# A change to a kernel

A Trainium2 kernel in raw Bass. Each change is traced through the code before it is run; then its result is given, and at the end why.

## The inputs

The reference program's inputs, by name, type and shape:

~~~text
x: float32 [32, 128, 256]
ctx_1024: float32 [32, 128, 256]
g_xattn: float32 [1]
g_ffn: float32 [1]
L0_xattn_Wi: float32 [256, 256]
L0_xattn_bi: float32 [256]
L0_xattn_Wg: float32 [256, 256]
L0_xattn_bg: float32 [256]
L0_xattn_A: float32 [256, 256]
L0_xattn_Bm: float32 [256, 256]
L0_xattn_Wo: float32 [256, 256]
L0_xattn_bo: float32 [256]
L0_xattn_decay: float32 [1, 16, 1]
L0_ffn_w_shared_in: float32 [256, 512]
L0_ffn_w_shared_out: float32 [256, 256]
L0_ffn_w1_shared: float32 [256, 512]
L0_ffn_w2: float32 [8, 256, 256]
L0_ffn_w_gate: float32 [256, 8]
L0_ffn_gate_bias: float32 [8]
~~~

## The kernel

This version passes the check below. Parts that the changes do not touch are left out, as marked.

~~~python
from contextlib import ExitStack
import concourse.bass as bass
from concourse import mybir
F32 = mybir.dt.float32
F32R = mybir.dt.float32r
F16 = mybir.dt.float16
U32 = mybir.dt.uint32
I32 = mybir.dt.int32
ALU = mybir.AluOpType
ACT = mybir.ActivationFunctionType
AX_X = mybir.AxisListType.X
P = 128
B, S, D = 32, 128, 256
# ... lines 14 to 21 left out
TILES = S // STEPS
EPS = 1e-5
WARMUP = 6
PSCALE = 256.0
# ... lines 26 to 52 left out
def gated_layer(nc, x, ctx_in, g_xattn, g_ffn, Wi, bi, Wg, bg, A, Bm, Wo, bo, decay,
                w_shared_in, w_shared_out, w1_shared, w2, w_gate, gate_bias, out):
    with ExitStack() as stack:
# ... lines 56 to 80 left out
        split["w2"] = (sb("w2_hi", [P, KC, E, D], F16), sb("w2_lo", [P, KC, E, D], F16))
# ... lines 82 to 88 left out
        scale = sb("scale", [P, 6])
# ... lines 90 to 96 left out
        out_un = sb("out_un", [P, 2])
# ... lines 98 to 130 left out
        x1 = two("x1", [P, HALVES, D])
# ... lines 132 to 140 left out
        acc = [raw_sq[n] for n in ("Wi", "Wg", "Bm", "A")] + [WgT, BmT, raw_sq["Wo"], raw_sq["so"]] + raw_w2
# ... lines 142 to 155 left out
        near, rounded, needed, upto, before = (sb(n, [P, E]) for n in ("near", "rounded", "needed", "upto", "before"))
# ... lines 157 to 183 left out
        ld = sb("ld", [P, HALVES, E])
        lt = sb("lt", [P, HALVES, E])
# ... lines 186 to 195 left out
        bank = [stack.enter_context(nc.psum_tensor(f"bank{n}", [P, 512], F32)) for n in range(6)]
# ... lines 197 to 203 left out
        setup_pe = sem("setup_pe")
# ... lines 205 to 210 left out
        w2_lo = sem("w2_lo")
# ... lines 212 to 241 left out
        duo_done, y_ready = sem("duo_done"), sem("y_ready")
# ... lines 243 to 245 left out
        top_ready, ld_ready, lt_ready = sem("top_ready"), sem("ld_ready"), sem("lt_ready")
        numden, rden_ready, ex_ready, esum_ready, rsum_ready, rsg_ready = (
# ... lines 248 to 250 left out
        so_done, acc_ready = sem("so_done"), sem("acc_ready")
        pair_done = [sem(f"pair_done{k}") for k in range(E)]
        pair_half = sem("pair_half")
        pair_used = [sem(f"pair_used{k}") for k in range(E)]
        BIASES = 16 * 2
        SMALL = 16 * 4
        B_WO, B_SO, B_INP, B_GATE, B_T2, B_LG, B_COUNT = 4, 0, 2, 3, 0, 3, 1
# ... lines 258 to 262 left out
        def flat(t3):
            return t3.rearrange("p a b -> p (a b)")
# ... lines 265 to 273 left out
        class Static:
            static = True
            def n(self, m):
                return m + 1
# ... lines 278 to 283 left out
            def nth(self, m):
                return m - DENSE + 1
            def pairs(self, m, n):
                return E * (m - DENSE) + n + 1
            def context(self, m):
                return 16 * BLOCKS * (m // 2 + 1)
            def has(self, m):
                return 0 <= m < TILES
            def tile(self, m):
                return m
        LAST = TILES + 3
        def run(eng, iteration):
            for i in range(1, LAST):
# ... lines 297 to 314 stand in the diff
            return flat(rec[1][:, :, :])
        def duo_chunk(n):
            q = next(q for q in range(len(CHUNKS)) if n < duos_before(q + 1))
            j = n - duos_before(q)
            return q, j, min(2, blocks_of(q) - 2 * j)
        def evacuated(i, slot):
            return max(n for at, ns in DUOS.items() if at <= (i, slot) for n in ns) + 1
        first = Static()
        block = stack.enter_context(nc.Block())
        @block.sync
        def _(sp):
# ... lines 326 to 375 left out
            def store_y(n):
# ... lines 377 to 380 left out
                sp.wait_ge(y_ready, n + 1)
# ... lines 382 to 389 left out
            def store_out(t):
                sp.wait_ge(combined, t + 1)
                sp.dma_start(o_tiles[t], acc[t][:, :, :].rearrange("p s d -> p (s d)")).then_inc(out_done[t % 2], 16)
            def iteration(i, k):
# ... lines 394 to 407 left out
                for t in sum((COMBINE.get((i - 1, slot), ()) for slot in range(STEPS)), ()):
                    store_out(t)
                for slot in range(STEPS):
                    for n in DUOS.get((i, slot), ()):
# ... lines 412 to 418 left out
                if k.dense(i - 3):
                    sp.wait_ge(pair_used[E - 1], k.nth(i - 3))
                    sp.dma_start(o_tiles[i - 3], acc[i - 3][:, :, :].rearrange("p s d -> p (s d)")).then_inc(out_done[(i - 3) % 2], 16)
# ... lines 422 to 425 left out
        def _(pe):
# ... lines 427 to 477 left out
            def pair(n, m):
                q, s = n // 2, n % 2
                last = token_product(pair_bank(n, m)[:, :],
                                     lambda part, kc: split["w2"][part][:, kc, 2 * q:2 * q + 2, :].rearrange("p e c -> p (e c)"),
                                     hid_s[m % 2], s, True)
                last.then_inc(pair_done[n], 1)
# ... lines 484 to 530 left out
            def x1_transposed(c, k):
                if not k.has(c):
                    return
                if k.has(c - 1):
                    pe.wait_ge(acc_ready, k.n(c - 1))
# ... lines 536 to 549 left out
            def gate_product(a, k):
# ... lines 551 to 556 left out
                if (a - 1, 1) in DUOS:
                    pe.wait_ge(y_ready, evacuated(a - 1, 1))
                feature_product(bank[B_GATE], "gate", ret_s[a % 2], True).then_inc(gate_done, 1)
            def addend_bm(a, k):
                if not k.has(a):
                    return
                pe.wait_ge(bias_in, k.n(a))
                rec_flat = flat(rec[a % 2][:, :, :])
                feature_product(rec_flat, "bm", ret_s[a % 2], False).then_inc(bm_done, 1)
# ... lines 566 to 580 left out
            transposed(bank[3], raw_sq["Wi"]).then_inc(setup_pe, 1)
            pe.wait_ge(load["Wg"], 16)
            transposed(bank[4], raw_sq["Wg"]).then_inc(setup_pe, 1)
            pe.wait_ge(load["Bm"], 16)
            transposed(bank[5], raw_sq["Bm"]).then_inc(setup_pe, 1)
            x_transposed(0, first)
            pe.wait_ge(setup_act, 3)
            composed(flat(rec[1][:, :, :]), WgT).then_inc(setup_pe, 1)
# ... lines 589 to 598 left out
            last.then_inc(setup_pe, 1)
# ... lines 600 to 602 left out
            transposed(bank[5], raw_sq["A"]).then_inc(setup_pe, 1)
            composed(flat(rec[1][:, :, :]), BmT).then_inc(setup_pe, 1)
# ... lines 605 to 611 left out
            last.then_inc(setup_pe, 1)
            pe.wait_ge(setup_act, 6)
            pe.wait_ge(setup_dve, 7)
            addend_bm(0, first)
# ... lines 616 to 623 left out
            addend_bm(1, first)
# ... lines 625 to 647 left out
            def duos_at(i, slot):
                for n in DUOS.get((i, slot), ()):
                    if n == 0:
                        pe.wait_ge(w2_lo, E)
                    if (i, slot) == (TILES, 0):
                        pe.wait_ge(st_ready, STEPS * TILES)
                    elif (i, slot) == (TILES, 1) and n % 2:
                        pe.wait_ge(lg_ready, first.n(TILES - 2))
                    elif (i, slot) in ((TILES, 4), (TILES, 5)):
                        pe.wait_ge(y_ready, n)
                    elif (i, slot) == (TILES + 1, 0):
                        if n % 2:
                            pe.wait_ge(lg_ready, first.n(TILES - 1))
                        else:
                            pe.wait_ge(pair_used[3], first.nth(TILES - 2))
                    elif i >= TILES:
                        pe.wait_ge(y_ready, n - 1)
                    elif slot == 0:
                        if (i - 1, 5) in DUOS:
                            pe.wait_ge(y_ready, evacuated(i - 1, 5))
                    elif slot == 1:
# ... lines 669 to 675 stand in the diff
                    elif slot == 2:
                        if (i - 1, 5) in DUOS:
                            pe.wait_ge(y_ready, evacuated(i - 1, 5))
                    elif slot == 3:
                        pe.wait_ge(x1_ready, i)
                    else:
                        pe.wait_ge(y_ready, evacuated(i, 2))
                    duo(n, duo_bank(n, i, slot))
            def iteration(i, k):
                a, c, d, e, f = i + 1, i - 1, i - 2, i - 3, i + 2
# ... lines 686 to 691 left out
                duos_at(i, 0)
# ... lines 693 to 696 left out
                if e == TILES - 3:
                    pe.wait_ge(pair_used[1], k.nth(e))
                    pair(5, e)
# ... lines 700 to 711 left out
                duos_at(i, 1)
                recurrence(i, 2, k)
                inp_product(a, k)
                if e == TILES - 3:
                    pe.wait_ge(pair_used[2], k.nth(e))
                    pair(6, e)
                duos_at(i, 2)
                recurrence(i, 3, k)
                if k.has(d):
                    if d == 0:
                        pe.wait_ge(so_split, 1)
                    pe.wait_ge(sil_w_ready, k.n(d))
                    pe.wait_ge(hs_hi, k.n(d))
                    pe.wait_ge(hs_lo, k.n(d))
                    for s in range(HALVES):
                        last = token_product(bank[B_SO][:, s * D:(s + 1) * D],
                                             lambda part, kc: split["so"][part][:, kc, :], hs_s, s, s == 0)
                    last.then_inc(so_done, 1)
                duos_at(i, 3)
                if e == TILES - 3:
                    pe.wait_ge(pair_used[4], k.nth(e))
# ... lines 733 to 760 stand in the diff
                    pe.wait_ge(y_ready, evacuated(TILES, 2))
                    pair(3, d)
                if d == TILES - 1:
                    pe.wait_ge(pair_used[6], k.nth(d - 1))
                    pair(2, d)
                    pe.wait_ge(pair_used[7], k.nth(d - 1))
                    pair(3, d)
                recurrence(i, 6, k)
                x_transposed(f, k)
                addend_a(a, k)
                if k.has(c):
                    pe.wait_ge(xn2_hi, k.n(c))
                    pe.wait_ge(xn2_lo, k.n(c))
                    if c == 0:
# ... lines 775 to 784 stand in the diff
                    pe.wait_ge(pair_used[0], k.nth(d))
                    pair(5, d)
                if d == TILES - 1:
                    pe.wait_ge(hid_ready, k.n(d))
                    pair(4, d)
                    pe.wait_ge(acc_ready, k.n(d))
                    pair(5, d)
                recurrence(i, 7, k)
                if k.has(c):
                    for q in range(len(CHUNKS)):
# ... lines 795 to 804 left out
                        pe.wait_ge(gt_ready, k.n(a))
                    else:
                        pe.wait_ge(lg_ready, k.n(d))
                    if c >= TILES - 2:
                        pe.wait_ge(y_ready, evacuated(i, 5))
                    for s in range(HALVES):
                        for kc in range(KC):
                            for v in xn2_s[c % 2]:
                                last = pe.matmul(bank[B_LG][:, s * 2 * E:(s + 1) * 2 * E], v[:, kc, s * P:(s + 1) * P],
# ... lines 814 to 819 stand in the diff
                    pe.wait_ge(pair_used[2], k.nth(d))
                    pair(7, d)
                if d == TILES - 1:
                    pe.wait_ge(y_ready, len(AT))
                    pair(6, d)
                    pair(7, d)
            run(pe, iteration)
        @block.scalar
        def _(act):
            def tanh_step(i, t, k):
                if k.has(i):
# ... lines 831 to 833 left out
                    act.activation(step_of(state[i % 2], t), step_of(rec[i % 2], t), ACT.Tanh,
                                   scale=1.0 / PSCALE).then_inc(st_ready, 1)
# ... lines 836 to 856 left out
            def wo_preset(c, k):
# ... lines 858 to 864 left out
                if (c, 3) in DUOS:
                    act.wait_ge(y_ready, evacuated(c, 3))
                if c == TILES - 1:
                    act.wait_ge(pair_used[3], k.nth(TILES - 3))
# ... lines 869 to 887 left out
            def gate_tanh(a, k):
# ... lines 889 to 893 left out
                for kc in range(KC):
                    last = act.activation(gt[a % 2][:, kc, :], bank[B_GATE][:, kc * TOK:(kc + 1) * TOK],
                                          ACT.Tanh, bias=half_gate_bias[:, kc:kc + 1], scale=0.5)
                last.then_inc(gt_ready, 1)
            def x_normalised(f, k):
# ... lines 899 to 903 left out
                for s in range(HALVES):
                    last = act.activation(xn1[f % 2][:, s, :], x_sb[f % 2][:, s * D:(s + 1) * D], ACT.Identity,
                                          bias=nr1[f % 2][:, s:s + 1], scale=rs1[f % 2][:, s:s + 1])
                last.then_inc(xn1_ready, 1)
            def x1_normalised(c, k):
                if not k.has(c):
                    return
                act.wait_ge(ln2_shift, k.n(c))
                if k.has(c - 1):
                    act.wait_ge(t2_done, k.n(c - 1))
                for s in range(HALVES):
# ... lines 915 to 920 stand in the diff
                act.mul(raw_w2[e][:, :, :], raw_w2[e][:, :, :], scale[:, W2:W2 + 1]).then_inc(scaled, 1)
                act.wait_ge(scaled, e + 4)
                act.copy(split["w2"][0][:, :, e, :], raw_w2[e][:, :, :]).then_inc(ffn2_hi, 1)
            act.wait_ge(consts, 1)
            act.activation(tgf[:, :], minus_half[:, 0:1], ACT.Silu).then_inc(setup_act, 1)
            x_normalised(0, first)
            context_squares(0, first)
            act.wait_ge(setup_pe, 1)
            act.copy(flat(split["inp"][0][:, :, :]), bank[3][:, :]).then_inc(setup_act, 1)
            act.wait_ge(setup_pe, 2)
            act.copy(flat(WgT[:, :, :]), bank[4][:, :]).then_inc(setup_act, 1)
            act.wait_ge(setup_pe, 3)
            act.mul(flat(BmT[:, :, :]), bank[5][:, :], PSCALE).then_inc(setup_act, 1)
            ret_high(0, first)
            act.wait_ge(setup_pe, 4)
# ... lines 936 to 942 left out
            act.wait_ge(setup_pe, 6)
            act.mul(flat(whole_a[:, :, :]), bank[5][:, :], -0.5 * PSCALE).then_inc(setup_act, 1)
            act.mul(flat(a16[0][:, :, :]), bank[5][:, :], 0.5 * PSCALE).then_inc(setup_act, 1)
            act.wait_ge(setup_pe, 7)
# ... lines 947 to 951 left out
            act.activation(tgx[:, :], gx[:, :], ACT.Tanh)
            act.wait_ge(setup_act, 1)
            act.activation(tgf[:, :], gf[:, :], ACT.Tanh).then_inc(setup_act, 1)
# ... lines 955 to 969 left out
            act.mul(flat(raw_wide["sh"][:, :, :]), flat(raw_wide["sh"][:, :, :]), scale[:, SH:SH + 1]).then_inc(scaled, 1)
# ... lines 971 to 973 left out
            act.wait_ge(setup_pe, 8)
# ... lines 975 to 977 left out
            def y_evacuated(i, slot):
                for n in DUOS.get((i, slot), ()):
# ... lines 980 to 985 left out
                    act.copy(y_sb[n % RING][:, cols], duo_bank(n, i, slot)[:, cols]).then_inc(y_ready, 1)
            def y_evacuated_at(i, spot):
                if i < TILES:
                    slots = {2: (0, 1), 3: (2,), 5: (3, 4), 6: (5,)}.get(spot, ())
                else:
                    slots = (spot - 1,)
                for slot in slots:
                    y_evacuated(i, slot)
            def iteration(i, k):
# ... lines 995 to 997 left out
                if i == 1:
                    act.wait_ge(load["wgate"], 16)
                    act.wait_ge(scale_chain, 7)
                    act.mul(flat(raw_wgate[:, :, :]), flat(raw_wgate[:, :, :]), scale[:, WGATE:WGATE + 1]).then_inc(scaled, 1)
# ... lines 1002 to 1005 left out
                if k.has(d):
# ... lines 1007 to 1009 left out
                    act.activation(flat(sil_w[:, :, :]), bank[B_W1A][:, :], ACT.Silu, scale=in_un[:, 1:2]).then_inc(sil_w_ready, 1)
                if k.has(d):
                    if k.has(d - 1):
                        act.wait_ge(so_done, k.n(d - 1))
                    act.wait_ge(hs_ready, k.n(d))
                    act.copy(flat(hs_s[0][:, :, :]), flat(hs[:, :, :])).then_inc(hs_hi, 1)
                y_evacuated_at(i, 1)
                if i == 1:
                    act.mul(flat(raw_wide["w1"][:, :, :]), flat(raw_wide["w1"][:, :, :]), scale[:, W1:W1 + 1]).then_inc(scaled, 1)
                tanh_step(i, 2, k)
                y_evacuated_at(i, 2)
                bias_set(a, k)
                if i == 1:
                    act.wait_ge(scaled, 3)
                    act.copy(flat(split["w1"][0][:, :, :]), flat(raw_wide["w1"][:, :, :])).then_inc(wide_hi, 1)
                if 2 <= i <= 4:
# ... lines 1026 to 1031 stand in the diff
                        if k.dense(d - 2):
                            act.wait_ge(pair_done[E - 1], k.nth(d - 2))
                        act.copy(flat(hid_s[d % 2][0][:, :, :]), flat(hid[:, :, :])).then_inc(hid_hi, 1)
                    else:
# ... lines 1036 to 1063 stand in the diff
                tanh_step(i, 7, k)
                if k.has(c):
                    act.wait_ge(sha_done, k.n(c))
                    if k.has(c - 1):
                        act.wait_ge(hs_ready, k.n(c - 1))
                    act.activation(flat(sil_s[:, :, :]), bank[B_SHA][:, :], ACT.Silu, scale=in_un[:, 0:1]).then_inc(sil_s_ready, 1)
                if 2 <= i <= 3:
                    w2_high(3 * (i - 2) + 2)
            run(act, iteration)
        @block.vector
        def _(dve):
# ... lines 1075 to 1085 left out
            def power_scales(lo, hi, n, sums):
# ... lines 1087 to 1091 left out
                dve.tensor_scalar(scale[:, cols].bitcast(I32), wsum[:, cols].bitcast(I32), POW2, None, ALU.bitwise_and).then_inc(scale_chain, 1)
                dve.wait_ge(scale_chain, n + 3)
                dve.tensor_scalar(scale[:, cols], scale[:, cols], HEADROOM, None, ALU.mult).then_inc(scale_chain, 1)
                dve.wait_ge(scale_chain, n + 4)
                dve.reciprocal(unscale[:, cols], scale[:, cols]).then_inc(scale_chain, 1)
            def gated_state(i, t, k):
# ... lines 1098 to 1107 left out
                dve.scalar_tensor_tensor(out=u_hi[p][:, :, :], in0=gate, scalar=1.0, in1=old,
                                         op0=ALU.add, op1=ALU.mult).then_inc(uh_ready, 1)
                dve.scalar_tensor_tensor(out=u_full[p][:, :, :], in0=gate, scalar=1.0, in1=old,
                                         op0=ALU.add, op1=ALU.mult).then_inc(uf_ready, 1)
# ... lines 1112 to 1114 left out
            def add_pair(n, m, k):
                if not k.dense(m):
                    return
                q, s = n // 2, n % 2
                o = acc[m][:, s, :]
                dve.wait_ge(pair_done[n], k.nth(m))
                dve.wait_ge(acc_ready, k.n(m))
                if n >= 2:
                    dve.wait_ge(pair_used[n - 2], k.nth(m))
                dve.scalar_tensor_tensor(out=o, in0=pair_bank(n, m)[:, 0:D], scalar=wts[m % 2][:, s, 2 * q:2 * q + 1],
                                         in1=o, op0=ALU.mult, op1=ALU.add).then_inc(pair_half, 1)
                dve.wait_ge(pair_half, k.pairs(m, n))
                dve.scalar_tensor_tensor(out=o, in0=pair_bank(n, m)[:, D:2 * D], scalar=wts[m % 2][:, s, 2 * q + 1:2 * q + 2],
                                         in1=o, op0=ALU.mult, op1=ALU.add).then_inc(pair_used[n], 1)
            def combine_first(t):
                dve.wait_ge(gathered[t % FETCHED], 64 * (t // FETCHED + 1))
                dve.wait_ge(mix_ready, t + 1)
                dve.wait_ge(acc_ready, t + 1)
                for s in range(HALVES):
                    last = dve.scalar_tensor_tensor(out=acc[t][:, s, :], in0=yg[t % FETCHED][:, s, 0, :], scalar=mix[:, t, s, 0:1],
                                                    in1=acc[t][:, s, :], op0=ALU.mult, op1=ALU.add)
                last.then_inc(first_added, 1)
            def combine_second(t):
                dve.wait_ge(first_added, t + 1)
                for s in range(HALVES):
# ... lines 1140 to 1145 stand in the diff
                    combine_second(t)
            def places(q):
                n, base = 2 * CHUNKS[q][1], 7 * q
                pre = bank[B_COUNT]
                dve.wait_ge(prefix_done, q + 1)
                dve.tensor_scalar(near[:, :], pre[:, n * E:(n + 1) * E], 1.0 / P, (P - 1) / (2.0 * P), ALU.mult, ALU.add).then_inc(routing, 1)
                dve.wait_ge(routing, base + 1)
                dve.tensor_scalar(rounded[:, :], near[:, :], ROUND, None, ALU.add).then_inc(routing, 1)
                dve.wait_ge(routing, base + 2)
                dve.tensor_scalar(needed[:, :], rounded[:, :], -ROUND, None, ALU.add).then_inc(routing, 1)
                dve.wait_ge(routing, base + 3)
                dve.tensor_tensor_scan(upto[:, :], ones8[:, :], needed[:, :], 0.0, ALU.mult, ALU.add).then_inc(routing, 1)
# ... lines 1158 to 1164 left out
                dve.scalar_tensor_tensor(out=place[:, 0:n, :], in0=before[:, :].unsqueeze(1).to_broadcast([P, n, E]), scalar=float(P),
                                         in1=pre[:, 0:n * E].rearrange("p (g e) -> p g e", g=n),
                                         op0=ALU.mult, op1=ALU.add).then_inc(routing, 1)
            def rows(q):
# ... lines 1169 to 1175 left out
                dve.tensor_reduce(counted[:, 0:blocks], reached[:, 0:blocks, :], AX_X, ALU.add).then_inc(routed, 1)
                dve.wait_ge(routed, step + 1)
                dve.tensor_reduce(slots_f[:, 0:2 * n], placed[:, 0:n, :, :].rearrange("p g k e -> p (g k) e"), AX_X,
                                  ALU.add).then_inc(routed, 1)
# ... lines 1180 to 1186 left out
                dve.tensor_reduce(packed[:, 0:words], weighted[:, 0:words, :], AX_X, ALU.add).then_inc(routed, 1)
                dve.wait_ge(routed, step + 6)
                dve.tensor_copy(table[q][:, :], packed[:, 0:words]).then_inc(routed, 1)
            def context_turned(a, k):
                if not k.has(a):
                    return
                if k.has(a - 1):
                    dve.wait_ge(c2_ready, k.n(a - 1))
                dve.wait_ge(c_in[a % 2], k.context(a))
                dve.transpose(flat(c_turned[:, :, :]), flat(c_sb[a % 2][:, :, :])).then_inc(turned, 1)
            def scanned(a, k):
# ... lines 1198 to 1200 left out
                dve.tensor_tensor_scan(r[a % 2][:, :, :, :].rearrange("p c b t -> p (c b t)"),
                                       dmask[:, :, :, :].rearrange("p c b t -> p (c b t)"),
                                       c2[a % 2][:, :, :, :].rearrange("p c b t -> p (c b t)"),
                                       0.0, ALU.mult, ALU.add).then_inc(r_ready, 1)
# ... lines 1205 to 1223 left out
            def blend(a, k):
# ... lines 1225 to 1230 left out
                dve.scalar_tensor_tensor(out=flat(cn[a % 2][:, :, :]), in0=flat(gt[a % 2][:, :, :]), scalar=-1.0,
                                         in1=flat(inp[a % 2][:, :, :]), op0=ALU.add, op1=ALU.mult).then_inc(cn_ready, 1)
            def projected(c, k):
# ... lines 1234 to 1237 left out
                dve.scalar_tensor_tensor(out=x1[c % 2][:, :, :].rearrange("p s d -> p (s d)"), in0=bank[B_WO][:, :],
                                         scalar=unscale[:, WO:WO + 1], in1=xr_sb[c % 2][:, :],
                                         op0=ALU.mult, op1=ALU.add).then_inc(x1_ready, 1)
# ... lines 1241 to 1253 left out
            def x_variance(f, k):
# ... lines 1255 to 1257 left out
                dve.tensor_scalar(ve1[f % 2][:, :], mv1[f % 2][:, :, 1], EPS, None, ALU.add)
# ... lines 1259 to 1270 left out
            context_turned(0, first)
# ... lines 1272 to 1286 left out
            dve.wait_ge(setup_pe, 5)
            dve.tensor_tensor(half_gate_bias[:, :], bank[4][:, 0:KC], cols[:, KC:2 * KC], ALU.add).then_inc(setup_dve, 1)
# ... lines 1289 to 1291 left out
            context_turned(1, first)
# ... lines 1293 to 1313 left out
            context_turned(2, first)
# ... lines 1315 to 1324 left out
            dve.tensor_tensor(fold[:, :], scale[:, WO:SH], tg[:, :], ALU.mult).then_inc(scale_chain, 1)
# ... lines 1326 to 1337 left out
            def hidden_scales():
# ... lines 1339 to 1346 left out
                dve.tensor_tensor(out_un[:, 0:1], unhidden[:, 0:1], unscale[:, SO:SO + 1], ALU.mult).then_inc(scale_chain, 1)
            def expert_scales():
# ... lines 1349 to 1351 left out
                dve.tensor_tensor(out_un[:, 1:2], unhidden[:, 1:2], unscale[:, W2:W2 + 1], ALU.mult).then_inc(scale_chain, 1)
                dve.wait_ge(scale_chain, 22)
                dve.tensor_tensor(tgf_un[:, :], out_un[:, 1:2], tgf, ALU.mult).then_inc(scale_chain, 1)
                dve.wait_ge(scale_chain, 23)
            def odds(d, k):
                if not k.has(d):
                    return
                dve.wait_ge(numden, k.n(d))
# ... lines 1360 to 1363 left out
                dve.tensor_reduce(esum[:, :], ex[:, :, :], AX_X, ALU.add).then_inc(esum_ready, 1)
            def weighed(d, k):
# ... lines 1366 to 1372 left out
                if k.dense(d):
                    dve.wait_ge(picked_ready, k.nth(d))
                    dve.tensor_tensor(wts[d % 2][:, :, :], picked[:, :, :],
                                      rsg[:, :].unsqueeze(2).to_broadcast([P, HALVES, E]), ALU.mult).then_inc(wts_ready, 1)
                    dve.wait_ge(wts_ready, k.nth(d))
# ... lines 1378 to 1380 left out
            def iteration(i, k):
# ... lines 1382 to 1384 left out
                if k.has(d):
                    dve.wait_ge(lg_done, k.n(d))
                    product = bank[B_LG][:, 0:HALVES * 2 * E].rearrange("p (s v e) -> p s v e", s=HALVES, v=2)
                    dve.scalar_tensor_tensor(out=lg_b[:, :, :], in0=product[:, :, 0, :], scalar=in_un[:, 2:3],
                                             in1=gb_all[:, :].unsqueeze(1).to_broadcast([P, HALVES, E]),
                                             op0=ALU.mult, op1=ALU.add).then_inc(lg_b_ready, 1)
                    dve.wait_ge(lg_b_ready, k.n(d))
                    dve.scalar_tensor_tensor(out=lg[:, :, :], in0=product[:, :, 1, :], scalar=in_un[:, 2:3], in1=lg_b[:, :, :],
                                             op0=ALU.mult, op1=ALU.add).then_inc(lg_ready, 1)
# ... lines 1394 to 1408 left out
                ret_low(a, k)
                if k.has(d):
                    dve.wait_ge(top_ready, k.n(d))
                    dve.tensor_tensor(ld[:, :, :], top[:, :, :], top[:, :, 0:1].to_broadcast([P, HALVES, E]),
                                      ALU.subtract).then_inc(ld_ready, 1)
                x_stats(f, k)
                if i == 1:
                    expert_max(1)
                    expert_max(2)
# ... lines 1418 to 1423 stand in the diff
                    add_pair(5, e, k)
                combined_at(i, 1)
                gated_state(i, 2, k)
                projected(c, k)
                if k.has(d):
                    dve.wait_ge(w1_done, k.n(d))
                    dve.wait_ge(sil_w_ready, k.n(d))
                    if k.has(d - 1):
                        dve.wait_ge(hid_hi, k.n(d - 1))
                        dve.wait_ge(hid_lo, k.n(d - 1))
                    dve.scalar_tensor_tensor(out=flat(hid[:, :, :]), in0=bank[B_W1B][:, :], scalar=hid_in[:, 1:2],
                                             in1=flat(sil_w[:, :, :]), op0=ALU.mult, op1=ALU.mult).then_inc(hid_ready, 1)
                if k.dense(d) and d >= TILES - 2:
                    dve.wait_ge(hs_hi, k.n(d))
                    dve.wait_ge(so_done, k.n(d - 1))
                    low(flat(hs_s[1][:, :, :]), flat(hs[:, :, :]), flat(hs_s[0][:, :, :]), hs_lo)
                if k.has(f):
# ... lines 1441 to 1448 stand in the diff
                combined_at(i, 2)
                if i == 1:
                    expert_max(3)
                gated_state(i, 3, k)
                if k.has(c):
                    dve.wait_ge(x1_ready, k.n(c))
                    for s in range(HALVES):
                        last = dve.bn_stats(st2[c % 2][:, s, :], x1[c % 2][:, s, :])
                    last.then_inc(ln2_stats, 1)
# ... lines 1458 to 1460 left out
                    last.then_inc(ln2_aggr, 1)
                    dve.wait_ge(ln2_aggr, k.n(c))
                    dve.tensor_scalar(ve2[c % 2][:, :], mv2[c % 2][:, :, 1], EPS, 1.0 / XSCALE ** 2, ALU.add, ALU.mult)
                    dve.tensor_scalar(nm2[c % 2][:, :], mv2[c % 2][:, :, 0], -1.0, None, ALU.mult).then_inc(ln2_var, 1)
                if k.dense(d) and d >= TILES - 2:
                    dve.wait_ge(hid_hi, k.n(d))
                    if k.dense(d - 2):
                        dve.wait_ge(pair_done[E - 1], k.nth(d - 2))
                    low(flat(hid_s[d % 2][1][:, :, :]), flat(hid[:, :, :]), flat(hid_s[d % 2][0][:, :, :]), hid_lo)
# ... lines 1470 to 1492 stand in the diff
                    if d == 0:
                        dve.wait_ge(setup_dve, 9)
                    dve.wait_ge(lt_ready, k.n(d))
                    dve.tensor_scalar(num[:, :, :], lt[:, :, :], 1.0, None, ALU.add)
                    dve.tensor_scalar(den[:, :, :], lt[:, :, :], -1.0, 1.0, ALU.mult, ALU.add).then_inc(numden, 1)
                    dve.wait_ge(chosen_ready, k.n(d))
                    for n in range(HALVES):
                        if k.dense(d):
                            o = hot[:, n, :, :]
# ... lines 1502 to 1506 left out
                    last.then_inc(hot_ready, 1)
                if k.dense(d):
                    odds(d, k)
                if k.dense(d):
                    dve.wait_ge(hot_ready, k.n(d))
                    for n in range(HALVES):
                        last = dve.tensor_tensor(hot_w[:, n, :, :], hot[:, n, :, :],
                                                 ex[:, n, 0:2].unsqueeze(2).to_broadcast([P, 2, E]), ALU.mult)
                    last.then_inc(hot_w_ready, 1)
# ... lines 1516 to 1521 stand in the diff
                blend(a, k)
                if k.has(c):
                    dve.wait_ge(xn2_hi, k.n(c))
                    if k.has(c - 1):
# ... lines 1526 to 1545 stand in the diff
                    expert_max(7)
# ... lines 1547 to 1572 stand in the diff
                combined_at(i, 7)
            run(dve, iteration)
        @block.gpsimd
        def _(pool):
            pool.memset(minus_half[:, :], -0.5)
            pool.memset(ident[:, :], 0.0).then_inc(zeros_pool := sem("zeros_pool"), 1)
            pool.wait_ge(zeros_pool, 1)
            pool.affine_select(out=ident[:, :], in_=ident[:, :], compare_op=ALU.not_equal, fill=1.0, base=0,
                               pattern=[[-1, P]], channel_multiplier=1).then_inc(consts, 1)
            def low(n, whole, hi, signal):
# ... lines 1583 to 1590 left out
            def w2_low(e):
                pool.wait_ge(ffn2_hi, e + 2)
                low(split["w2"][1][:, :, e, :], raw_w2[e][:, :, :], split["w2"][0][:, :, e, :], w2_lo)
# ... lines 1594 to 1641 left out
                                        bass.IndirectOffsetOnAxis(ap=slots_i[q][:, at:at + 1], axis=0),
                                        bounds_check=blocks_of(q) * P - 1, oob_is_err=False).then_inc(gathered[t % FETCHED], 16)
            SCATTERS, GATHERS = {}, {}
            def spread(plan, tiles, spots):
                rows = [(t, s, pick) for t in tiles for s in range(HALVES) for pick in range(2)]
                for row, at in zip(rows, spots, strict=True):
                    plan.setdefault(at, []).append(row)
            def slots(*iterations, each=1):
                return [(i, t) for i in iterations for t in range(STEPS) for _ in range(each)]
            spread(SCATTERS, range(0, 3), slots(5, 6)[:12])
# ... lines 1652 to 1658 stand in the diff
            def moves(i, t):
                if i < TILES and ((i, t) in SCATTERS or (i, t) in GATHERS):
                    pool.wait_ge(st_ready, STEPS * i + t + 1)
                for row in SCATTERS.get((i, t), ()):
                    scatter(*row)
                for row in GATHERS.get((i, t), ()):
                    gather(*row)
            def iteration(i, k):
                c, d, f = i - 1, i - 2, i + 2
                moves(i, 0)
                moves(i, 1)
                if k.has(d) and d < TILES - 2:
                    pool.wait_ge(hs_hi, k.n(d))
                    if k.has(d - 1):
                        pool.wait_ge(so_done, k.n(d - 1))
# ... lines 1674 to 1716 left out
~~~

## The check

Each version is built for the chip and then run in the instruction-level simulator with its race detector on. The run must end, and the outputs must be finite and agree with the reference within bounds. A version can fail by a data race, a semaphore race, a deadlock, NaN or inf, wrong values, a read of memory that it has not written, or a refusal by the build. The simulator fills memory that was never written with NaN and refuses most reads of bytes that still belong to an earlier tile. The race detector takes semaphore waits and drains, with what follows from them, as order. Queue order serves between TensorE's matmuls and transposes, except in the row-tile case below; on another engine it does not order a compute instruction's write after an earlier compute instruction's read, whatever the distance. It also counts as data races, when nothing orders them, two engines on one PSUM bank and 32-partition quadrant, reads included; two matmuls from different row tiles of one tiling mode into one bank and quadrant; and two Pool instructions in which different Q7 cores both read or both write the same 16 partitions, the cores being counted from each operand's start partition. A wait on an engine's compute instruction covers its earlier compute instructions. Most reads of SBUF or PSUM bytes last written under another tensor's name are refused, padding included.

## Change 1, to the kernel above

~~~diff
--- before.py
+++ after.py
@@ -297,18 +297,18 @@
                 iteration(i, first)
         AT = ([(i, slot) for i in (7, 8) for slot in (0, 1, 2, 3, 5)] + [(11, slot) for slot in (2, 3, 5)]
               + [(12, slot) for slot in (0, 1, 2, 3, 5)] + [(13, slot) for slot in (0, 1, 2, 5)] + [(14, 5)]
-              + [(15, slot) for slot in (0, 1, 2, 3, 5)] + [(16, slot) for slot in (0, 1, 1, 2, 2, 3, 4, 5)]
+              + [(15, slot) for slot in range(5)] + [(16, slot) for slot in (0, 1, 1, 2, 2, 3, 4, 5)]
               + [(17, slot) for slot in (0, 0, 1, 1, 2, 2)])
         DUOS = {}
         for n, at in enumerate(AT):
             DUOS.setdefault(at, []).append(n)
         START = [AT[duos_before(q)][0] for q in range(len(CHUNKS))]
-        COMBINE = {(11, 6): (0,), (12, 6): (1, 2), (15, 2): (3,), (15, 6): (4,), (16, 3): (5,), (16, 5): (6,), (17, 1): (7,), (17, 2): (8,),
-                   (17, 4): (9,), (17, 5): (10,), (17, 7): (11, 12)}
+        COMBINE = {(11, 6): (0,), (12, 6): (1, 2), (15, 5): (3,), (15, 6): (4,), (16, 3): (5,), (16, 5): (6,), (16, 7): (7,), (17, 1): (8,),
+                   (17, 2): (9,), (17, 3): (10,), (17, 6): (11,), (17, 7): (12,)}
         def duo_bank(n, i, slot):
             if i < TILES:
                 if i == TILES - 1:
-                    return bank[{0: 5, 1: 3, 2: 2, 3: 4, 5: 3}[slot]][:, :]
+                    return bank[{0: 5, 1: 3, 2: 2, 3: 4, 4: 3}[slot]][:, :]
                 return bank[{0: 5, 1: 3, 2: 5, 3: 4, 5: 5}[slot]][:, :]
             if n % 2 or (i, slot) == (TILES, 4):
                 return bank[3][:, :]
@@ -669,7 +669,7 @@
                         pe.wait_ge(lg_ready, i - 1)
                     elif i == TILES - 1 and slot == 2:
                         pe.wait_ge(inp_ready, TILES)
-                    elif i == TILES - 1 and slot == 5:
+                    elif i == TILES - 1 and slot == 4:
                         pe.wait_ge(y_ready, evacuated(i, 1))
                     elif slot == 2 and (i, 0) in DUOS:
                         pe.wait_ge(y_ready, evacuated(i, 0))
@@ -733,28 +733,26 @@
                     pair(7, e)
                 recurrence(i, 4, k)
                 gate_product(a, k)
-                addend_bm(a, k)
                 duos_at(i, 4)
                 if k.dense(d):
                     pe.wait_ge(hid_hi, k.n(d))
                     pe.wait_ge(hid_lo, k.n(d))
-                if d == TILES - 3:
-                    pe.wait_ge(y_ready, evacuated(TILES - 1, 2))
-                    pair(0, d)
                 if d >= TILES - 2 and k.dense(d):
                     pe.wait_ge(pair_used[5 if d == TILES - 2 else 4], k.nth(d - 1))
                     pair(0, d)
                     pe.wait_ge(pair_used[6 if d == TILES - 2 else 5], k.nth(d - 1))
                     pair(1, d)
                 recurrence(i, 5, k)
+                addend_bm(a, k)
+                duos_at(i, 5)
                 x1_transposed(c, k)
                 for q in range(len(CHUNKS)):
                     if d == last_of(q):
                         prefix(q)
-                duos_at(i, 5)
                 if d == TILES - 3:
+                    pe.wait_ge(y_ready, evacuated(TILES - 1, 2))
+                    pair(0, d)
                     pair(1, d)
-                    pair(2, d)
                 if d == TILES - 2:
                     pe.wait_ge(pair_used[7], k.nth(d - 1))
                     pair(2, d)
@@ -775,10 +773,9 @@
                         pe.wait_ge(wide_lo, 1)
                     feature_product(bank[B_SHA], "sh", xn2_s[c % 2], True).then_inc(sha_done, 1)
                 if d == TILES - 3:
+                    pair(2, d)
                     pe.wait_ge(y_ready, evacuated(TILES - 1, 3))
                     pair(3, d)
-                    pe.wait_ge(pair_used[0], k.nth(d))
-                    pair(4, d)
                 if d == TILES - 2:
                     pe.wait_ge(x1_ready, k.n(c))
                     pair(4, d)
@@ -814,6 +811,9 @@
                                                  wgate_s[:, kc, :], start=(s == 0 and kc == 0 and v is xn2_s[c % 2][0]),
                                                  stop=(kc == KC - 1 and v is xn2_s[c % 2][1]), skip_group_check=True)
                     last.then_inc(lg_done, 1)
+                if d == TILES - 3:
+                    pe.wait_ge(pair_used[0], k.nth(d))
+                    pair(4, d)
                 if d == TILES - 2:
                     pe.wait_ge(pair_used[1], k.nth(d))
                     pair(6, d)
@@ -915,6 +915,13 @@
                     last = act.activation(xn2[c % 2][:, s, :], x1[c % 2][:, s, :], ACT.Identity,
                                           bias=nr2[c % 2][:, s:s + 1], scale=rs2[c % 2][:, s:s + 1])
                 last.then_inc(xn2_ready, 1)
+            def log_tanh(d, k):
+                if not k.has(d):
+                    return
+                act.wait_ge(ld_ready, k.n(d))
+                if k.has(d - 1):
+                    act.wait_ge(numden, k.n(d - 1))
+                act.activation(flat(lt[:, :, :]), flat(ld[:, :, :]), ACT.Tanh, scale=0.5).then_inc(lt_ready, 1)
             def w2_high(e):
                 act.wait_ge(load["w2"], 16 * E)
                 act.wait_ge(scale_chain, 20)
@@ -1026,6 +1033,8 @@
                     w2_high(3 * (i - 2))
                 tanh_step(i, 3, k)
                 inp_biased(a, k)
+                if d == TILES - 1:
+                    log_tanh(d, k)
                 if k.has(d):
                     act.wait_ge(hid_ready, k.n(d))
                     if k.dense(d):
@@ -1036,28 +1045,26 @@
                         if d >= 6:
                             act.wait_ge(scattered, 16 * 4 * (d - 5))
                         act.copy(hid_rows[d % 6][:, :, 0, :], hid[:, :, :]).then_inc(hid_hi, 1)
-                    act.wait_ge(ld_ready, k.n(d))
-                    if k.has(d - 1):
-                        act.wait_ge(numden, k.n(d - 1))
-                    act.activation(flat(lt[:, :, :]), flat(ld[:, :, :]), ACT.Tanh, scale=0.5).then_inc(lt_ready, 1)
+                if d < TILES - 1:
+                    log_tanh(d, k)
                 y_evacuated_at(i, 3)
                 tanh_step(i, 4, k)
                 y_evacuated_at(i, 4)
                 x_normalised(f, k)
-                x1_normalised(c, k)
                 gate_tanh(a, k)
                 tanh_step(i, 5, k)
+                x1_normalised(c, k)
+                y_evacuated_at(i, 5)
                 if k.has(c):
                     act.wait_ge(t2_done, k.n(c))
                     if k.has(c - 1):
                         act.wait_ge(w1_done, k.n(c - 1))
                     act.copy(flat(xn2_s[c % 2][0][:, :, :]), bank[B_T2][:, :]).then_inc(xn2_hi, 1)
-                y_evacuated_at(i, 5)
                 tanh_step(i, 6, k)
+                if 2 <= i <= 4:
+                    w2_high(3 * (i - 2) + 1)
                 context_squares(f, k)
                 y_evacuated_at(i, 6)
-                if 2 <= i <= 4:
-                    w2_high(3 * (i - 2) + 1)
                 if i == 1:
                     act.wait_ge(load["so"], 16)
                     act.mul(flat(split["so"][0][:, :, :]), flat(raw_sq["so"][:, :, :]), fold[:, 1:2]).then_inc(ffn2_hi, 1)
@@ -1140,6 +1147,16 @@
                     last = dve.scalar_tensor_tensor(out=acc[t][:, s, :], in0=yg[t % FETCHED][:, s, 1, :], scalar=mix[:, t, s, 1:2],
                                                     in1=acc[t][:, s, :], op0=ALU.mult, op1=ALU.add)
                 last.then_inc(combined, 1)
+            def shared_sum(d, k):
+                if not k.has(d):
+                    return
+                if d < 8:
+                    dve.wait_ge(setup_pe, 8)
+                else:
+                    dve.wait_ge(w2_lo, d - 7)
+                dve.wait_ge(so_done, k.n(d))
+                dve.scalar_tensor_tensor(out=flat(acc[d][:, :, :]), in0=bank[B_SO][:, :], scalar=out_un[:, 0:1],
+                                         in1=flat(x1[d % 2][:, :, :]), op0=ALU.mult, op1=ALU.add).then_inc(acc_ready, 1)
             def combined_at(i, slot):
                 for t in COMBINE.get((i, slot), ()):
                     combine_first(t)
@@ -1418,6 +1435,7 @@
                 if i == 2:
                     expert_scales()
                 if e == TILES - 3:
+                    add_pair(4, e, k)
                     add_pair(5, e, k)
                 if e == TILES - 2:
                     add_pair(4, e, k)
@@ -1441,8 +1459,6 @@
                     dve.wait_ge(ln1_stats, k.n(f))
                 x_aggregate(f, k)
                 x_variance(f, k)
-                if e == TILES - 3:
-                    add_pair(6, e, k)
                 if e == TILES - 2:
                     add_pair(6, e, k)
                     add_pair(7, e, k)
@@ -1470,23 +1486,18 @@
                 if i == 1:
                     hidden_scales()
                 if e == TILES - 3:
+                    add_pair(6, e, k)
                     add_pair(7, e, k)
                 combined_at(i, 3)
                 gated_state(i, 4, k)
                 combined_at(i, 4)
+                if d < TILES - 1:
+                    shared_sum(d, k)
                 if k.has(d):
-                    if d < 8:
-                        dve.wait_ge(setup_pe, 8)
-                    else:
-                        dve.wait_ge(w2_lo, d - 7)
-                    dve.wait_ge(so_done, k.n(d))
-                    dve.scalar_tensor_tensor(out=flat(acc[d][:, :, :]), in0=bank[B_SO][:, :], scalar=out_un[:, 0:1],
-                                             in1=flat(x1[d % 2][:, :, :]), op0=ALU.mult, op1=ALU.add).then_inc(acc_ready, 1)
                     dve.wait_ge(top_ready, k.n(d))
                     for n in range(HALVES):
                         last = dve.max_index(top_at[:, n, :], top[:, n, :], lg[:, n, :])
                     last.then_inc(top_at_ready, 1)
-                context_turned(f, k)
                 if k.has(d):
                     dve.wait_ge(top_at_ready, k.n(d))
                     dve.tensor_copy(chosen[:, :, :], top_at[:, :, 0:2]).then_inc(chosen_ready, 1)
@@ -1516,6 +1527,8 @@
                     dve.wait_ge(hot_w_ready, k.nth(d))
                     dve.tensor_tensor(picked[:, :, :], hot_w[:, :, 0, :], hot_w[:, :, 1, :], ALU.add).then_inc(picked_ready, 1)
                     weighed(d, k)
+                if d == TILES - 1:
+                    shared_sum(d, k)
                 if i == 1:
                     expert_max(4)
                 gated_state(i, 5, k)
@@ -1526,20 +1539,20 @@
                         dve.wait_ge(w1_done, k.n(c - 1))
                     dve.tensor_tensor(flat(xn2_s[c % 2][1][:, :, :]), bank[B_T2][:, :], flat(xn2_s[c % 2][0][:, :, :]),
                                       ALU.subtract).then_inc(xn2_lo, 1)
-                add_pair(0, d, k)
                 if d >= TILES - 2:
+                    add_pair(0, d, k)
                     add_pair(1, d, k)
                 combined_at(i, 5)
                 gated_state(i, 6, k)
+                context_turned(f, k)
                 for q in range(len(CHUNKS)):
                     if d == last_of(q):
                         places(q)
                 if not k.dense(d):
                     odds(d, k)
                     weighed(d, k)
-                if i < TILES:
-                    for t in COMBINE.get((i, 6), ()):
-                        combine_first(t)
+                for t in COMBINE.get((i, 6), ()):
+                    combine_first(t)
                 if i == 1:
                     expert_max(5)
                     expert_max(6)
@@ -1547,26 +1560,26 @@
                     dve.wait_ge(wmax_ready, 5 + E)
                     dve.tensor_reduce(wmax[:, W2:W2 + 1], w2max[:, :], AX_X, ALU.max).then_inc(wmax_ready, 1)
                 if d == TILES - 3:
+                    add_pair(0, d, k)
                     add_pair(1, d, k)
-                add_pair(2, d, k)
                 if d >= TILES - 2:
+                    add_pair(2, d, k)
                     add_pair(3, d, k)
                 gated_state(i, 7, k)
                 for q in range(len(CHUNKS)):
                     if d == last_of(q):
                         rows(q)
                 scanned(f, k)
-                if i < TILES:
-                    for t in COMBINE.get((i, 6), ()):
-                        combine_second(t)
+                for t in COMBINE.get((i, 6), ()):
+                    combine_second(t)
                 if i == 1:
                     dve.wait_ge(ffn2_hi, 1)
                     dve.scalar_tensor_tensor(out=flat(split["so"][1][:, :, :]), in0=flat(raw_sq["so"][:, :, :]), scalar=fold[:, 1:2],
                                              in1=flat(split["so"][0][:, :, :]),
                                              op0=ALU.mult, op1=ALU.subtract).then_inc(so_split, 1)
                 if d == TILES - 3:
+                    add_pair(2, d, k)
                     add_pair(3, d, k)
-                    add_pair(4, d, k)
                 if d == TILES - 1:
                     for n in range(4, E):
                         add_pair(n, d, k)
@@ -1652,7 +1665,7 @@
             spread(SCATTERS, range(3, 7), slots(9, 10))
             spread(GATHERS, range(0, 3), slots(11, 12)[:12])
             spread(SCATTERS, range(7, 11), [(13, t) for t in (0, 1, 2, 3, 4, 4, 5, 5, 6, 6, 7, 7)] + slots(14)[:4])
-            spread(GATHERS, range(3, 7), [(14, t) for t in (4, 5, 5, 6, 6, 7, 7)] + [(15, 0)] + [(16, t) for t in (0, 1, 2, 3, 4, 4, 4, 4)])
+            spread(GATHERS, range(3, 7), [(14, t) for t in (4, 5, 5, 6, 6, 7, 7)] + [(15, 0)] + [(16, t) for t in (0, 0, 1, 1, 2, 2, 3, 3)])
             spread(SCATTERS, range(11, 13), slots(15))
             spread(GATHERS, range(7, 11), slots(17, each=2))
             spread(GATHERS, range(11, 13), [(18, 0)] * 8)
~~~

### Trace

1. Hunks in order.
- AT moves the (15,5) duo to (15,4); COMBINE re-times tiles 3, 7, 8, 9, 10, 11; duo_bank's last tile maps slot 4 to bank 3; duos_at's condition follows.
- PE: addend_bm goes after recurrence 5, duos_at(i,5) ahead of x1_transposed; pairs 0, 2 and 4 of tile TILES-3 go later.
- ACT: log_tanh is factored out, earlier for d = TILES-1; x1_normalised goes after tanh 5; y_evacuated_at(i,5) ahead of the xn2_hi copy; w2_high ahead of context_squares.
- DVE: shared_sum is factored out, later for the last tile; context_turned goes to after gated_state 6; add_pairs are regrouped; the spot-6 combines lose `if i < TILES`.
- Pool: gathers of tiles 5 and 6 go to (16,0..3).

2. Numbers. The plan lists have 8 slots per iteration, so STEPS = 8, TILES = 16, i = 1..18. Dense tiles appear to be 13, 14, 15. AT counts: 10 duos at 7 and 8 (n 0..9), 12 at 11..13 (10..21), 22 at (14,5), 23..27 at 15, 28..35 at 16, 36..41 at 17. The total stays 42, so parities and `len(AT)` do not move.

3. Does bank 3 at (15,4) clash? Duo 24 at (15,1) used bank 3; `elif i == TILES - 1 and slot == 4: pe.wait_ge(y_ready, evacuated(i, 1))` waits for its copy. gate_product(16) does not run. The next writer is the logits of c = 14: `pe.wait_ge(y_ready, evacuated(i, 5))` gives 27 + 1 = 28, which includes slot 4. ACT's map `5: (3, 4)` copies slot 4 at spot 5, so no duo is lost.

4. PE/ACT order at 15. PE: duo (15,4), recurrence 5, x1_transposed, pairs 0 and 1, recurrence 6, SHA, pair 2, a wait for y of slot 3, pair 3. ACT: gate_tanh, tanh 5, x1_normalised, y of slots 3 and 4, then `act.wait_ge(t2_done, k.n(c))`. x1_normalised needs ln2_shift and the previous t2_done, both earlier. No cycle.

5. PE/ACT order at 16. Duo 35 at (16,5) does `pe.wait_ge(y_ready, n)`, 35, meaning duo 34's copy, and PE now meets it before x1_transposed(15). Would ACT sit on t2_done(15) first? `y_evacuated_at(i, 5)` now precedes that wait, and spot 5 for i ≥ 16 is slot 4, duo 34. That moved line closes the cycle.

6. Pairs of tile 13. PE order: 0, 1 (slot 5), 2, 3 (slot 6), 4 after the logits, 5, 6, 7 at i = 16. DVE adds 0, 1 before gated_state 7, 2, 3 after it, 4, 5 at (16,1), 6, 7 at (16,3). Recurrence 7 needs gated_state 6, which comes ahead of all these adds on DVE but those of tile 12 and earlier; it needs none of pairs 0 to 7 of tile 13. Pair 4 waits pair_used[0], pair 6 pair_used[2], pair 7 pair_used[4]: every matching add comes ahead of anything that depends on the waiting pair. `k.pairs(m, n)` needs order 0..7 then tile 14; tile 14's adds start at (16,5). That holds.

7. pair_bank's text is left out. Could a later pair meet a new tenant? Pairs 0 and 3 keep their y_ready waits. Pair 2's bank was already held across SHA and the logits, so taking it later only shortens the hold. The later release is covered by pair 6's wait, and ACT's `act.wait_ge(pair_used[3], k.nth(TILES - 3))` still guards wo_preset(15).

8. Tile 14. Pair(0,14) waits pair_used[5] and pair(1,14) pair_used[6] at PE slot 4 of 16. add_pair(6,13) is now DVE slot 3, after hid and the x1 statistics of c = 15. Those need only PE work of slots up to 3, so PE is not waiting on itself.

9. COMBINE 7 at (16,7). Its gathers run in Pool's 17, slots 0 and 1, with `moves(i, 0)` and `moves(i, 1)` first and no st_ready wait for i ≥ 16. By the row counts they need the chunk ending at n = 33, (16,3), copied at ACT spot 4 of 16 and stored by SP in iteration 16. SP's `store_out(7)` comes at the head of iteration 17, after those stores. DVE blocks at (16,7) until the gather lands, which needs nothing from DVE's 17.

10. COMBINE 8, 9, 10 at (17,1), (17,2), (17,3). Their gathers are Pool (17,2..7). A slot in yg needs an earlier tile combined, and combines stay in ascending order. Could Pool stop on late DVE work at 17 before slot 7? The visible low work is bounded by `d < TILES - 2`, false at d = 15; lines 1674 to 1716 are left out, so this rests on the visible ones.

11. COMBINE 11 at (17,6), gathered at (18,0). The last duos are at (17,2), copied at ACT spot 3, after log_tanh(15) and the hid copy. Those need DVE slots 1 and 2 of 17. Duo 36 needs pair_used[3] of tile 14, added at (16,6); odd 37 needs lg_ready of 15, DVE slot 0. SP stores y of 17 after store_out(7), already possible. Both combine_first and combine_second lose the guard, so tile 11 is done once, and first_added and combined keep ascending counts.

12. log_tanh(15): its waits `ld_ready` and `numden` travel with it, so ld is not read early and lt is not overwritten under num and den. shared_sum carries setup_pe or w2_lo and so_done. For d = 15 it follows weighed; every add_pair waits acc_ready, and PE's pair(5,15) waits acc_ready at slot 6 while DVE reaches the sum at slot 4. For earlier tiles x1_transposed waits acc_ready(c-1) before retaking bank 0.

13. context_turned keeps c2_ready and c_in. ACT's context_squares(f) follows tanh 6; DVE issues the transpose after gated_state 6, which needs tanh 6, and scanned(f) follows. Its removed place held no other wait. w2_high keeps the order of its e values, so ffn2_hi and scaled counts are unchanged.

14. addend_bm(a): it adds into rec[a % 2] while tanh and recurrence of i use rec[i % 2]. It still precedes addend_a(a) and the next iteration's steps on the same PE queue, where the Trainium skill's TensorE page says matmuls start and complete in program order. Who waits on bm_done is left out; a wait of a later iteration is met as before.

15. Gathers of tiles 5 and 6 at (16,0..3): 8 spots, 16 in all with the 8 before, so the strict zip holds. DVE takes them at (16,3) and (16,5). Tile 3 at (15,5) and 4 at (15,6) finish before tile 5 is needed.

16. Weighing: no fault was found. The riskiest new access is duo 35 on bank 3 ahead of x1_transposed(15), closed by `y_evacuated_at(i, 5)` before the t2_done wait. The residue is a deadlock through unprinted Pool waits at i = 17, or a race on an unprinted bm_done consumer. The forecast is that the version passes.

Verdict before the run: it passes the check (chance of passing: 80 in 100).

### Result

The version passed the check.

## Why change 1 passed

A near version deadlocked:

~~~text
DeadlockException: Deadlock detected!
simulate(): machine quiescent with 7 timeline(s) still parked — deadlock:
  Core 0: DVE is stuck at I-10774 (TensorScalarPtr, kernel.py:1147): first_added (Sem213) is 12 and must be >= 13. Everything found on this core that adds to it has run; DVE I-10772 (TensorScalarPtr, kernel.py:1141) is the last in program order.
  Core 0: PE is stuck at I-11445 (EventSemaphore, just after kernel.py:458): barrier_Pool_Activation_PE_DVE_SP_release (Sem97) is 0 and must be >= 1. PL I-11452 (EventSemaphore) would add 4, but comes 1 instruction after I-11451, where PL is stuck.
[cut]
~~~

From that version to this one:

~~~diff
--- before.py
+++ after.py
@@ -1552,7 +1552,6 @@
                     odds(d, k)
                     weighed(d, k)
-                if i < TILES:
-                    for t in COMBINE.get((i, 6), ()):
-                        combine_first(t)
+                for t in COMBINE.get((i, 6), ()):
+                    combine_first(t)
                 if i == 1:
                     expert_max(5)
@@ -1572,7 +1571,6 @@
                         rows(q)
                 scanned(f, k)
-                if i < TILES:
-                    for t in COMBINE.get((i, 6), ()):
-                        combine_second(t)
+                for t in COMBINE.get((i, 6), ()):
+                    combine_second(t)
                 if i == 1:
                     dve.wait_ge(ffn2_hi, 1)
~~~

The easiest place to break is tile 11's move in `COMBINE` from (17, 7) to `(17, 6): (11,)`. Spot 6 has its own loops on DVE, one for `combine_first` and one for `combine_second`, and in the kernel before the change both stood under `if i < TILES`. There every spot-6 entry was (11, 6), (12, 6) or (15, 6), so with TILES = 16 the guard skipped nothing. It would skip i = 17. The version drops the guard from both loops, so tile 11 raises `first_added` to 12 and tile 12, at (17, 7), raises it to 13.

The near version differs only in keeping those guards. Tiles 0 to 10 give 11 increments, tile 11 is skipped, and `combine_first(12)` makes 12. `combine_second(12)` then runs `dve.wait_ge(first_added, t + 1)`, which is 13. The message matches: `first_added (Sem213) is 12 and must be >= 13`, with DVE I-10772 the last adder in program order and DVE I-10774 stuck. PE waits at the closing barrier behind it.

The deciding rule comes from the code: these waits use the tile number as the count, so every tile in `COMBINE` must be combined once, in ascending order.

On a chip. No chip run of this version is shown, and a pass in the simulator leaves that open.

The trace in hindsight. The forecast was right. Step 11 decided it: it saw that both spot-6 loops "lose the guard, so tile 11 is done once" and that the counts stay ascending, though step 16 ranked another access as riskier.

Step 7 is false in "Pair 2's bank was already held across SHA and the logits, so taking it later only shortens the hold". Before, `add_pair(2, d, k)` stood ahead of `gated_state(i, 7, k)`; now it follows. The take moved past SHA, and the release moved later too.

Steps 2, 7, 9, 10, 13 and 14 rested partly on left-out lines: `DENSE`, `pair_bank`, the chunk bounds, Pool's remaining waits, `gated_state` and the consumers of `bm_done`. The pass settles the doubts of step 16 about Pool and `bm_done` for the simulator only.

To carry over. When a schedule table gains an entry at a new iteration, check that every loop reading that spot reaches it, guards included. Where waits use the item number as a semaphore count, recount the increments with that item skipped.
